# A change to a kernel

A Trainium2 kernel in Tile. Each change is traced through the code before it is run; then its result is given, and at the end why.

## The inputs

From the reference program:

~~~python
kernel_name = 'mk_pixart_resid_d1_seqx_r4_b2ca75'
~~~

The reference program's inputs, by name, type and shape:

~~~text
x: float32 [2, 1024, 256]
cond_1024: float32 [2, 256]
ctx_1024: float32 [2, 77, 256]
L0_xcond_attn1_wq: float32 [256, 1024]
L0_xcond_attn1_wk: float32 [256, 1024]
L0_xcond_attn1_wv: float32 [256, 1024]
L0_xcond_attn1_wo: float32 [1024, 256]
L0_xcond_attn1_bo: float32 [256]
L0_xcond_attn2_wq: float32 [256, 1024]
L0_xcond_attn2_wk: float32 [256, 1024]
L0_xcond_attn2_wv: float32 [256, 1024]
L0_xcond_attn2_wo: float32 [1024, 256]
L0_xcond_attn2_bo: float32 [256]
L0_xcond_ff_w1: float32 [256, 2048]
L0_xcond_ff_b1: float32 [2048]
L0_xcond_ff_w2: float32 [1024, 256]
L0_xcond_ff_b2: float32 [256]
L0_xcond_norm1_w: float32 [256, 512]
L0_xcond_norm1_b: float32 [512]
L0_xcond_norm2_w: float32 [256, 512]
L0_xcond_norm2_b: float32 [512]
L0_xcond_norm3_w: float32 [256, 512]
L0_xcond_norm3_b: float32 [512]
L0_ffn_w1: float32 [1024, 256]
L0_ffn_b1: float32 [1024]
L0_ffn_w2: float32 [256, 1024]
L0_ffn_b2: float32 [256]
~~~

## The kernel

This version passes the check below. Parts that the changes do not touch are left out, as marked.

~~~python
from contextlib import ExitStack
import concourse.bass as bass
import concourse.tile as tile
from concourse import mybir
from concourse.masks import make_identity
from concourse._compat import with_exitstack
FP = mybir.dt.float32
BF = mybir.dt.bfloat16
I32 = mybir.dt.int32
AF = mybir.ActivationFunctionType
ALU = mybir.AluOpType
AX = mybir.AxisListType
ET = mybir.EngineType
P = 128
B, S, D = 2, 1024, 256
CTX = 77
H, DH = 16, 64
NP = H // 2
INNER = H * DH
DFF = 4 * D
F = 1024
NT = B * S // P
TB = S // P
DC = D // P
# ... lines 25 to 28 left out
def block_kernel(ctx: ExitStack, tc: tile.TileContext, a: dict, out: bass.AP):
    nc = tc.nc
    PSUM = bass.MemoryType.PSUM
    def g(name):
        return a["L0_" + name]
    ps2 = ctx.enter_context(tc.tile_pool(name="ps2", bufs=2, space=PSUM))
    def two_banks(name):
        return ps2.tile([P, 1024], FP, tag="s", name=name)
    const = ctx.enter_context(tc.tile_pool(name="const", bufs=1))
    small = ctx.enter_context(tc.tile_pool(name="small", bufs=2))
    hpool = ctx.enter_context(tc.tile_pool(name="hT", bufs=2))
    w8 = ctx.enter_context(tc.tile_pool(name="w8", bufs=2))
    dram = ctx.enter_context(
        tc.tile_pool(name="dram", bufs=1, space=bass.MemoryType.DRAM)
    )
    r_sb = const.tile([P, NT, D], FP, name="r_sb")
# ... lines 45 to 47 left out
    ident_bf = const.tile([P, P], BF, name="ident_bf")
# ... lines 49 to 71 left out
    def normed(dst, src, mv, rstd, i):
        nc.vector.tensor_scalar(
            dst, src, mv[:, i, 0:1], rstd[:, i : i + 1], ALU.subtract, ALU.mult
        )
    class Norm:
        def __init__(self, n, b, xnp, tag="xn"):
            self.n, self.b, self.xnp, self.tag = n, b, xnp, tag
            self.mv = small.tile([P, TB, 2], FP, tag="mv8", name="mv")
            self.r = small.tile([P, TB], FP, tag="r8", name="r8")
            self.nm = small.tile([P, TB], FP, tag="nm8", name="nm8")
            self.xn = {}
        def stats(self, t):
            st = small.tile([P, 6], FP, tag="st6", name="st")
            nc.vector.bn_stats(st, r_sb[:, self.b * TB + t, :])
            nc.vector.bn_aggr(self.mv[:, t, :], st)
        def root(self):
            w = small.tile([P, TB], FP, tag="w8", name="w8")
            nc.vector.tensor_scalar_add(w, self.mv[:, :, 1], EPS)
            newton_rsqrt(self.r, w, TB)
# ... lines 91 to 93 left out
        def root_on_pool(self, lo, n):
            w = small.tile([P, TB], FP, tag="w8", name="w8")[:, :n]
            t = small.tile([P, TB], FP, tag="nr8", name="nr")[:, :n]
# ... lines 97 to 106 left out
        def centred(self, t):
            half = t // 4
            if t % 4 == 0:
                self.xn[half] = self.xnp.tile([P, 4, D], FP, tag=self.tag, name="xn")
            nc.scalar.activation(
                self.xn[half][:, t % 4, :], r_sb[:, self.b * TB + t, :], AF.Identity,
                bias=self.nm[:, t : t + 1], scale=self.r[:, t : t + 1],
            )
        def transposes(self, half, c, bank):
            if half == 0 and c == 0:
                self.hT = hpool.tile([P, DC, S], FP, tag="hT", name=f"h{self.n}T_{self.b}")
            for i in range(4):
                nc.tensor.transpose(
                    bank[:, i * P : (i + 1) * P],
                    self.xn[half][:, i, c * P : (c + 1) * P],
# ... lines 122 to 134 left out
    NU = B * NP * 2
    SLOTS = TB // 2
    LAG = 7
    gu_stack = ExitStack()
    gu = gu_stack.enter_context(tc.tile_pool(name="gu", bufs=2))
    with ExitStack() as sa:
        p1 = sa.enter_context(tc.tile_pool(name="self1", bufs=1))
        p2 = sa.enter_context(tc.tile_pool(name="self2", bufs=2))
        p3 = sa.enter_context(tc.tile_pool(name="self3", bufs=16))
        psx = sa.enter_context(tc.tile_pool(name="psx", bufs=1, space=PSUM))
# ... lines 145 to 147 left out
        qTs, kTs, vs, aTs, pavs, wides, mbs = {}, {}, {}, {}, {}, {}, {}
        POOL_KB = 5
        SQ = 32
        md = [dram.tile([1024], FP, name=f"md{u}") for u in range(NU)]
        td = [dram.tile([2, 1024], FP, name=f"td{u}") for u in range(NU)]
        sT, maccs, paccs, rinvs, tots, few = {}, {}, {}, {}, {}, {}
        wqs, wks, wvs, wos = {}, {}, {}, {}
        def load_pair(n):
            at = n % NP * P
            for held, w in ((wks, "wk"), (wqs, "wq")):
                held[n] = p2.tile([P, DC, P], FP, tag=w, name=w)
                nc.sync.dma_start(
                    out=held[n],
# ... lines 161 to 178 left out
        vec = p1.tile([NV, P], FP, name="vec")
# ... lines 180 to 182 left out
        ctx_sb = w8.tile([CTX, B, D], FP, tag="aT", name="ctx_sb")
# ... lines 184 to 217 left out
        def piece_bank(name):
            return psx.tile([P, 512], FP, tag="f", name=name)
# ... lines 220 to 223 left out
        def project(b, pair, which, half):
            held, w = (qTs, wqs) if which == "q" else (kTs, wks)
            at = (b, pair)
            w = w[b * NP + pair]
            if half == 0:
                pool = w8 if which == "q" else p2
                held[at] = pool.tile([P, S], FP, tag=which + "T", name=which + "T")
            pp = piece_bank("pp")
# ... lines 232 to 236 left out
            o = held[at][:, half * 512 : (half + 1) * 512]
# ... lines 238 to 241 left out
        def values(b, grp, t):
            if t == 0:
                vs[b, grp] = w8.tile([P, TB, 2 * P], FP, tag="v", name="v")
            pp = piece_bank("pv1")
# ... lines 246 to 256 left out
        def back_to_tokens(b, grp, t):
            aT = aTs[b, grp]
            last = (b, grp) == (B - 1, NP // 2 - 1)
            po = two_banks("po_last")[:, :512] if last else piece_bank("po")
# ... lines 261 to 267 left out
                    )
            rv = r_sb[:, b * TB + t : b * TB + t + 2, :]
            due.append(lambda: nc.vector.tensor_tensor(
                rv, po.rearrange("p (t d) -> p t d", d=D), rv, ALU.add
            ))
        def place(u):
            return u // (2 * NP), u // 2 % NP, u % 2
        def scores(u, kb):
            b, pair, qh = place(u)
            sc = two_banks("sc")
            for j in range(2):
                rows = slice(j * DH, (j + 1) * DH)
                nc.tensor.matmul(
                    sc[:, j * 512 : (j + 1) * 512],
                    lhsT=kTs[b, pair][rows, kb * P : (kb + 1) * P],
                    rhs=qTs[b, pair][rows, qh * 512 : (qh + 1) * 512],
                    start=True,
                    stop=True,
                )
            sT[u, kb] = p3.tile([P, 1024], FP, tag="sT", name="sT")
            return sc
        def running_max(u, kb, sc):
            if kb == 1:
                maccs[u] = p1.tile([P, 1024], FP, tag="macc", name="macc")
            if kb:
                old = sT[u, 0] if kb == 1 else maccs[u]
                nc.vector.tensor_tensor(maccs[u], old, sc, ALU.max)
        def max_turned(u):
            wides[u] = p1.tile([P, 1024], FP, tag="wide", name="wide")
            nc.vector.transpose(wides[u], maccs.pop(u))
        def max_folded(u):
            quarters = small.tile([P, 4, SQ], FP, tag="mq", name="mq")
            nc.vector.tensor_reduce(
                quarters[:, 0, :], wides[u].rearrange("p (i k) -> p i k", k=SQ), AX.X, ALU.max
            )
            for i in range(1, 4):
                nc.vector.tensor_reduce(
                    quarters[:SQ, i, :], quarters[i * SQ : (i + 1) * SQ, 0, :].unsqueeze(2),
                    AX.X, ALU.max,
                )
            col = small.tile([SQ, SQ], FP, tag="mcol", name="mcol")
            nc.vector.tensor_reduce(
                col, quarters[:SQ, :, :].rearrange("p i k -> p k i"), AX.X, ALU.max
            )
            row = small.tile([SQ, SQ], FP, tag="mrow", name="mrow")
            nc.vector.transpose(row, col)
            nc.sync.dma_start(out=md[u].rearrange("(p k) -> p k", k=SQ), in_=row)
            nc.sync.dma_start(out=wides[u], in_=md[u].partition_broadcast(P))
# ... lines 316 to 326 stand in the diff
            t = sT[u, kb]
            nc.scalar.activation(t, t, AF.Exp)
            if u == NU - 1:
                return
            if kb == 1:
                paccs[u] = p2.tile([P, 1024], FP, tag="pacc", name="pacc")
            if kb:
                old = sT[u, 0] if kb == 1 else paccs[u]
                nc.gpsimd.tensor_tensor(paccs[u], old, t, ALU.add)
        def times_v(u, kb):
            b, pair, qh = place(u)
            if kb == 0:
                pavs[u] = psx.tile([P, 512], FP, tag="av", name="pav")
            for j in range(2):
                at = pair % 2 * P + j * DH
                nc.tensor.matmul(
                    pavs[u][j * DH : (j + 1) * DH, :],
                    lhsT=vs[b, pair // 2][:, kb, at : at + DH],
                    rhs=sT[u, kb][:, j * 512 : (j + 1) * 512],
                    start=(kb == 0),
                    stop=(kb == TB - 1),
                )
            del sT[u, kb]
        def home(u):
            b, pair, qh = place(u)
            return aTs[b, pair // 2][:, pair % 2, qh * 512 : (qh + 1) * 512]
        def evacuated(u):
            b, pair, qh = place(u)
            if pair % 2 == 0 and qh == 0:
                aTs[b, pair // 2] = w8.tile([P, 2, S], FP, tag="aT", name="aT")
            nc.scalar.copy(home(u), pavs.pop(u))
        def sums_by_ones(tot, src, start, stop):
            for j in range(2):
                nc.tensor.matmul(
                    tot[j * DH : (j + 1) * DH, :512],
                    lhsT=ones[:, :DH],
                    rhs=src[:, j * 512 : (j + 1) * 512],
                    start=start,
                    stop=stop,
                )
        def sums_in_quarters(tot, src):
            for i in range(4):
                nc.tensor.matmul(
                    tot[i * SQ : (i + 1) * SQ, :256],
                    lhsT=ones[:, :SQ],
                    rhs=src[:, i * 256 : (i + 1) * 256],
                    start=True,
                    stop=True,
# ... lines 375 to 387 stand in the diff
                out=td[u][0, :].rearrange("(i n) -> i n", n=256),
                in_=rinvs[u].rearrange("(i k) n -> i k n", k=SQ)[:, 0, :256],
            )
            few[u] = small.tile([P, 8], FP, tag="few", name="few")
            nc.sync.dma_start(out=few[u], in_=td[u][0, :].rearrange("(p i) -> p i", i=8))
        def inverted_packed(u):
            t = few.pop(u)
            nc.vector.reciprocal(t, t)
            nc.sync.dma_start(out=td[u][1, :].rearrange("(p i) -> p i", i=8), in_=t)
            for j in range(2):
                nc.sync.dma_start(
                    out=rinvs[u][j * DH : (j + 1) * DH, :],
                    in_=td[u][1, j * 512 : (j + 1) * 512].partition_broadcast(DH),
                )
        def inverted(u, part):
            at = slice(part * P, (part + 1) * P)
            nc.vector.reciprocal(rinvs[u][:, at], rinvs[u][:, at])
        def normalised(u):
            nc.gpsimd.tensor_tensor(home(u), home(u), rinvs.pop(u), ALU.mult)
        h1T, mvs, rws, xns, pts = {}, {}, {}, {}, {}
        def first_stats(b, half):
            st = small.tile([P, 4, 6], FP, tag="st4", name="st")
            mv = mvs[b, half] = p1.tile([P, 4, 2], FP, tag="mv4", name="mv", bufs=4)
            rw = rws[b, half] = p1.tile([P, 3, 4], FP, tag="rw4", name="rw", bufs=4)
            for i in range(4):
                nc.vector.bn_stats(st[:, i, :], r_sb[:, b * TB + 4 * half + i, :])
                nc.vector.bn_aggr(mv[:, i, :], st[:, i, :])
            nc.vector.tensor_scalar(rw[:, 0, :], mv[:, :, 1], 1.0 + EPS, EPS * EPS, ALU.mult, ALU.add)
            nc.vector.tensor_scalar_add(rw[:, 1, :], mv[:, :, 1], EPS)
        def first_root(b, half):
            first_sqrt(b, half)
            first_inverse(b, half)
        def first_sqrt(b, half):
            rw = rws[b, half]
            nc.scalar.sqrt(rw[:, :2, :], rw[:, :2, :])
        def first_inverse(b, half):
            mv, rw = mvs[b, half], rws[b, half]
            nc.vector.reciprocal(rw[:, :2, :], rw[:, :2, :])
            nc.vector.scalar_tensor_tensor(
                rw[:, 2, :], mv[:, :, 0], -1.0, rw[:, 0, :], ALU.mult, ALU.mult
            )
        def first_xn(b, half, on_act):
            xn = xns[b, half] = p3.tile([P, 1024], FP, tag="sT", name="xn").rearrange(
                "p (i d) -> p i d", d=D
            )
            mv, rw = mvs[b, half], rws[b, half]
            for i in range(4):
                src = r_sb[:, b * TB + 4 * half + i, :]
                if on_act:
                    nc.scalar.activation(
                        xn[:, i, :], src, AF.Identity,
                        bias=rw[:, 2, i : i + 1], scale=rw[:, 0, i : i + 1],
                    )
                else:
                    normed(xn[:, i, :], src, mv, rw[:, 0, :], i)
        def first_turned(b, half):
            if b not in h1T:
                h1T[b] = hpool.tile([P, DC, S], FP, tag="hT", name=f"h1T_{b}")
            pt = pts[b, half] = two_banks("pt_ln")
            for c in range(DC):
                for i in range(4):
                    at = c * 512 + i * P
                    nc.tensor.transpose(
                        pt[:, at : at + P], xns[b, half][:, i, c * P : (c + 1) * P], ident
                    )
        def first_T(b, half):
            pt = pts.pop((b, half))
            for c in range(DC):
                nc.scalar.activation(
                    h1T[b][:, c, half * 512 : (half + 1) * 512],
                    pt[:, c * 512 : (c + 1) * 512],
# ... lines 459 to 462 left out
        def first_y(b, half):
            for i in range(4):
                v = r_sb[:, b * TB + 4 * half + i, :]
                nc.gpsimd.tensor_scalar(
                    v, v, mvs[b, half][:, i, 0:1], rws[b, half][:, 1, i : i + 1],
                    ALU.subtract, ALU.mult,
                )
        def shift_scale(n):
            pe = piece_bank("pe")
# ... lines 472 to 493 left out
        HK = H * CTX
        HALF = HK // 2
        REST = HALF - 4 * P
        KB = B * CTX
        GU = 10 * D
        gd = [dram.tile([P, DC, HK], FP, name=f"gd{b}") for b in range(B)]
        ud = [dram.tile([HK, D], FP, name=f"ud{b}") for b in range(B)]
        cT = const.tile([P, DC, B, CTX], FP, name="cT")
        cross_home = [gu.tile([P, GU], FP, tag="gu", name=f"cw{i}") for i in range(2)]
        class CrossPair:
            def __init__(self, pair):
                self.pair = pair
                home, at = cross_home[pair % 2], 0
                def part(n):
# ... lines 508 to 510 left out
                self.w = {k: part(DC * P) for k in ("wk", "wv", "wq")}
                self.g = home[:, : 2 * DC * KB]
                assert 2 * DC * KB <= at
                self.wo = part(D)
                self.kv, self.wqT = part(2 * KB), part(D)
                self.u = home[:, at - D : at - D + 2 * B * D]
                assert at + 2 * B * D - D <= GU
# ... lines 518 to 527 left out
            def keys_values(self):
                pk = piece_bank("pk2")
# ... lines 530 to 538 left out
            def queries_turned(self):
                pt = piece_bank("pt_wq")
                for c in range(DC):
                    at = slice(c * P, (c + 1) * P)
                    nc.tensor.transpose(pt[:, at], self.w["wq"][:, at], ident)
                nc.scalar.mul(self.wqT, pt[:, :D], QSCALE)
            def g_heads(self):
                pg = psx.tile([P, 1024], FP, tag="mb", name="pg")
                for c in range(DC):
                    for j in range(2):
                        rows = slice(j * DH, (j + 1) * DH)
                        nc.tensor.matmul(
                            pg[:, j * 512 + c * KB : j * 512 + (c + 1) * KB],
                            lhsT=self.wqT[rows, c * P : (c + 1) * P],
                            rhs=self.kv[rows, :KB],
                            start=True,
                            stop=True,
                        )
                nc.scalar.copy(
                    self.g.rearrange("p (j x) -> p j x", j=2),
                    pg.rearrange("p (j x) -> p j x", j=2)[:, :, : DC * KB],
                )
                gv = self.g.rearrange("p (j c b k) -> p j c b k", j=2, c=DC, b=B)
                for j in range(2):
                    at = (2 * self.pair + j) * CTX
                    for b in range(B):
                        nc.sync.dma_start(out=gd[b][:, :, at : at + CTX], in_=gv[:, j, :, b, :])
            def u_heads(self):
                pu = psx.tile([P, 1024], FP, tag="mb", name="pu2")
                for b in range(B):
                    for j in range(2):
                        rows = slice(j * DH, (j + 1) * DH)
                        nc.tensor.matmul(
                            pu[:CTX, j * 512 + b * D : j * 512 + (b + 1) * D],
                            lhsT=self.kv[rows, KB + b * CTX : KB + (b + 1) * CTX],
                            rhs=self.wo[rows, :],
                            start=True,
                            stop=True,
                        )
                nc.scalar.copy(self.u[:CTX, :], pu[:CTX, :])
                for j in range(2):
                    at = (2 * self.pair + j) * CTX
                    for b in range(B):
                        nc.sync.dma_start(
                            out=ud[b][at : at + CTX, :],
                            in_=self.u[:CTX, (j * B + b) * D : (j * B + b + 1) * D],
                        )
        def context_turned():
            pt = piece_bank("pt_c")
            for b in range(B):
                for c in range(DC):
                    at = (b * DC + c) * P
                    nc.tensor.transpose(
                        pt[:, at : at + CTX], ctx_sb[:, b, c * P : (c + 1) * P], ident[:CTX, :CTX]
                    )
            nc.scalar.copy(
                cT.rearrange("p c b k -> p b c k"),
# ... lines 596 to 606 stand in the diff
                at = half * HALF
                nc.sync.dma_start(
                    out=Us[b][:, half * 5 : half * 5 + 4, :],
                    in_=ud[b][at : at + 512, :].rearrange("(c p) d -> p c d", p=P),
                )
                nc.sync.dma_start(
# ... lines 613 to 630 stand in the diff
            scs2[n, half] = sc
        def cross_shifted(n, half):
            sc = scs2.pop((n, half))
            sv = sc.rearrange("p (i x) -> p i x", i=2)[:, :, : HB * CTX].rearrange(
                "p i (h k) -> p i h k", k=CTX
            )
            m = small.tile([P, 2, HB], FP, tag="m8", name="m8")
            nc.vector.tensor_reduce(m, sv, AX.X, ALU.max)
            prs2[n, half] = p3.tile([P, 1024], FP, tag="sT", name="pr2")
            ph = prs2[n, half][:, :HALF].rearrange("p (h k) -> p h k", k=CTX)
            nc.vector.tensor_tensor(
                ph.rearrange("p (i h) k -> p i h k", i=2),
                sv,
                m.unsqueeze(3).to_broadcast([P, 2, HB, CTX]),
                ALU.subtract,
            )
        def cross_exp(n, half):
            ph = prs2[n, half][:, :HALF]
            nc.scalar.activation(ph, ph, AF.Exp)
        def cross_divided(n, half):
            ph = prs2[n, half][:, :HALF].rearrange("p (h k) -> p h k", k=CTX)
            tot = small.tile([P, 2 * HB], FP, tag="t8", name="t8")
            nc.vector.tensor_reduce(tot, ph, AX.X, ALU.add)
            nc.vector.reciprocal(tot, tot)
            nc.gpsimd.tensor_tensor(
                ph, ph, tot.unsqueeze(2).to_broadcast([P, 2 * HB, CTX]), ALU.mult
            )
        pT2s = {}
        def cross_turned(n, part):
            pt = psx.tile([P, 1024], FP, tag="mb", name="pt_a") if part == 0 else piece_bank("pt_b")
            i, w = 0, REST if part else P
            for half in range(2):
                for c in ([4] if part else range(4)):
                    nc.tensor.transpose(
                        pt[:w, i * P : (i + 1) * P],
                        prs2[n, half][:, c * P : c * P + w],
                        ident,
                    )
                    i += 1
            t = pT2s[n, part] = p3.tile([P, 1024], FP, tag="sT", name="pT2")
            if part == 0:
                nc.scalar.copy(t[:, :512], pt[:, :512])
                nc.vector.tensor_copy(t[:, 512:], pt[:, 512:])
            else:
                nc.scalar.copy(t[:w, : 2 * P], pt[:w, : 2 * P])
                del prs2[n, 0], prs2[n, 1]
        def cross_out(n):
            b = n // TB
            po = psx.tile([P, 512], FP, tag="av", name="po2")
            for half in range(2):
                for c in range(5):
                    part, i, w = (1, half, REST) if c == 4 else (0, half * 4 + c, P)
                    nc.tensor.matmul(
                        po[:, :D],
                        lhsT=pT2s[n, part][:w, i * P : (i + 1) * P],
# ... lines 686 to 694 left out
        def norm_piece(n, b, half, c):
            bank = piece_bank("pt_n")
            norms[n, b].transposes(half, c, bank)
            norms[n, b].scaled(half, c, bank)
        def norm_begin(n, b):
            pool, tag = (p1, "xn") if (n, b) == (1, 0) else (p3, "sT")
            norms[n, b] = Norm(n, b, pool, tag)
        pieces, inner, extras = {}, {}, {}
        def at_slot(held, slot, *job):
            held.setdefault(slot, []).append(job)
        NG = B * NP // 2
        NS = NU * SLOTS
        for n in range(NG):
            b, grp = n // (NP // 2), n % (NP // 2)
            at = 4 * SLOTS * n
            for k in range(4):
                which, half = "kq"[k // 2], k % 2
                pieces[at + k if n else at + 4 + k] = (project, b, 2 * grp + 1, which, half)
                pieces[at + 28 + k if n < NG - 1 else NS + 8 + k] = (back_to_tokens, b, grp, 2 * k)
# ... lines 714 to 730 left out
        at_slot(extras, 5, add_row, TB, TB, bo1)
# ... lines 732 to 744 left out
        for t in range(TB):
# ... lines 746 to 749 left out
        at_slot(extras, first + 8, lambda: norms[1, 0].root_on_pool(0, TB))
        for k in range(4):
            at_slot(inner, first + (16, 20, 28, 32)[k], norm_piece, 1, 0, k // 2, k % 2)
        at_slot(extras, 112, load_g, 0)
        at_slot(extras, 112, load_u, 0)
        tail = {NS: [(0, 0)], NS + 1: [(0, 1)], NS + 2: [(1, 0)], NS + 3: [(1, 1)],
                NS + 4: [(2, 0)], NS + 5: [(2, 1)]}
        first_stats(0, 0)
        first_sqrt(0, 0)
        pv = piece_bank("pv")
        for i in range(24):
            nc.tensor.transpose(pv[:, P : 2 * P], ident, ident)
        nc.tensor.transpose(pv[:, :NV], vec, ident[:NV, :NV])
        first_inverse(0, 0)
        nc.vector.tensor_copy(vecT, pv[:, :NV])
        for n in range(3):
            v = vecT[:, 4 * n : 4 * n + DC]
            nc.vector.tensor_scalar_add(v, v, 1.0)
        first_xn(0, 0, True)
        first_y(0, 0)
        shift_scale(0)
        first_turned(0, 0)
        first_T(0, 0)
        first_stats(0, 1)
        first_root(0, 1)
        first_xn(0, 1, False)
        first_y(0, 1)
        project(0, 0, "k", 0)
        first_turned(0, 1)
        project(0, 0, "q", 0)
        first_T(0, 1)
        add_row(0, TB, bo1)
        due = []
        def exponentials(old):
            for at in old:
                shifted(*at)
                exponential(*at)
        def settle():
            while due:
                due.pop(0)()
        for slot in range(NS + 12):
            u, q = slot // SLOTS, slot % SLOTS
            new = [(u, 2 * q + i, scores(u, 2 * q + i)) for i in range(2)] if slot < NS else []
            for v, kb, sc in new:
                nc.scalar.copy(sT[v, kb], sc)
            v, k = (slot - LAG + 1) // SLOTS, (slot - LAG + 1) % SLOTS
            old = [(v, 2 * k + i) for i in range(2)] if 0 <= v < NU else []
            if q:
                settle()
            for job in inner.pop(slot, []):
                job[0](*job[1:])
            if q == 2 and 0 <= u - 1 < NU:
                max_placed(u - 1)
            for at in tail.get(slot, []):
                cross_scores(*at)
            fold = q == 0 and 0 <= u - 1 < NU
            if q == 2:
                for at in new:
                    running_max(*at)
            late = q == 2 and slot < NS
# ... lines 810 to 815 stand in the diff
                for at in new:
# ... lines 817 to 828 stand in the diff
                for i in range(2):
                    if w == NU - 1:
                        if k + i == 0:
                            tots[w] = piece_bank("tot_last")
                        sums_by_ones(tots[w], sT[w, 2 * k + i], k + i == 0, k == SLOTS - 1 and i == 1)
                    times_v(w, 2 * k + i)
# ... lines 835 to 850 stand in the diff
                n = slot - NS - 7
                cross_turned(n, 0)
                cross_turned(n, 1)
                cross_added(n, cross_out(n))
            if slot in pieces:
# ... lines 856 to 863 stand in the diff
                settle()
        assert not extras and not inner and max(pieces) < NS + 12
        mid, after = {}, {}
        norm_begin(1, 1)
        for t in range(TB):
            at_slot(after, (3, 3, 3, 3, 4, 4, 5, 5)[t], lambda t=t: norms[1, 1].stats(t))
            at_slot(*((after, 4), (mid, 5), (after, 6), (mid, 7))[t // 2],
                    lambda t=t: norms[1, 1].centred(t))
        at_slot(after, 3, lambda: norms[1, 1].root_on_pool(0, 4))
        at_slot(after, 5, lambda: norms[1, 1].root_on_pool(4, 4))
        for k in range(4):
            at_slot((mid, after)[k % 2], (6, 8)[k // 2], norm_piece, 1, 1, k // 2, k % 2)
            at_slot(after, 13 + k // 2, add_row, TB + 2 * k, 2, bo2)
        at_slot(after, 3, norm_begin, 2, 0)
        for t in range(TB):
            at_slot(after, 6 + t // 2, lambda t=t: norms[2, 0].stats(t))
            at_slot(*((after, 11), (mid, 12), (after, 12), (mid, 13))[t // 2],
                    lambda t=t: norms[2, 0].centred(t))
        at_slot(after, 9, lambda: norms[2, 0].root_on_pool(0, TB))
        for k in range(4):
            at_slot((mid, after)[k % 2], 13 + k // 2, norm_piece, 2, 0, k // 2, k % 2)
        ffw1 = []
        for c in range(DC):
            t = w8.tile([P, 2 * DFF], FP, tag="v", name=f"ffw1_{c}")
            nc.sync.dma_start(out=t, in_=g("xcond_ff_w1")[c * P : (c + 1) * P, :])
            ffw1.append(t)
        ffw2 = w8.tile([P, DFF // P, D], FP, tag="aT", name="ffw2")
        nc.sync.dma_start(out=ffw2, in_=g("xcond_ff_w2").rearrange("(c p) n -> p c n", p=P))
        w1T = w8.tile([P, DC, F], BF, tag="qT", name="w1T")
        w2T = w8.tile([P, F // P, D], BF, tag="qT", name="w2T")
        raws = {}
        for name in ("w1", "w2"):
            raws[name] = [
                p2.tile([P, 1024], FP, tag="kT" if name == "w1" else "pacc", name="raw")
                for _ in range(2)
            ]
            for i in range(2):
                if name == "w1":
                    src = g("ffn_w1").rearrange("(c p) d -> p c d", p=P)[:, 4 * i : 4 * i + 4, :]
                    dst = raws[name][i].rearrange("p (c d) -> p c d", d=D)
                else:
                    src = g("ffn_w2")[i * P : (i + 1) * P, :]
                    dst = raws[name][i]
                nc.sync.dma_start(out=dst, in_=src)
        sws, wqs8 = {}, {}
        parts = {}
        def ternary_sum(name, i):
            if i == 0:
                parts[name] = small.tile([P, 2], FP, tag="wpart", name="wpart")
            junk = p3.tile([P, 1024], FP, tag="sT", name="junk")
            nc.scalar.activation(
                junk, raws[name][i], AF.Abs, accum_out=parts[name][:, i : i + 1]
            )
            if i:
                nc.vector.tensor_tensor(
                    parts[name][:, 0:1], parts[name][:, 0:1], parts[name][:, 1:2], ALU.add
                )
        def ternary_scale(name):
            pm = piece_bank("pm")
            nc.tensor.matmul(
                pm[:, 0:1], lhsT=ones, rhs=parts[name][:, 0:1], start=True, stop=True
            )
            sw = sws[name] = const.tile([P, 1], FP, name="sw_" + name)
# ... lines 927 to 933 stand in the diff
                engine.tensor_scalar(t, t, -1.0, MAGIC, ALU.max, ALU.add)
            else:
                engine.tensor_scalar(t, t, parts[name], 1.0, ALU.mult, ALU.min)
        def ternary_round(name, i):
            nc.vector.tensor_scalar(
                wqs8[name][:, i * 1024 : (i + 1) * 1024], raws[name][i], MAGIC, None,
                ALU.subtract,
# ... lines 941 to 947 stand in the diff
                else:
                    at = i % 2 * F + (4 * k + i // 2) * P
                nc.tensor.transpose(pt[:, i, :], wq[:, at : at + P], ident_bf)
            if name == "w1":
                nc.scalar.copy(w1T[:, k, :], pt.rearrange("p f q -> p (f q)"))
            else:
                nc.scalar.copy(
                    w2T[:, 4 * k : 4 * k + 4, :].rearrange("p a d -> p (a d)"),
                    pt.rearrange("p f q -> p (f q)"),
                )
# ... lines 958 to 964 stand in the diff
        at_slot(after, 12, ternary_round, "w1", 0)
        for n, name, i in ((11, "w1", 1), (13, "w2", 0), (14, "w2", 1)):
            at_slot(after, n, ternary_clip, name, i, False, nc.vector)
            at_slot(after, n, ternary_clip, name, i, True, nc.vector)
            at_slot(after, n, ternary_round, name, i)
        for n in range(3, NT + 1):
            if n < NT:
                cross_scores(n, 0)
                cross_shifted(n, 0)
            for job in mid.pop(n, []):
                job[0](*job[1:])
            cross_turned(n - 1, 0)
            if n < NT:
                cross_exp(n, 0)
# ... lines 979 to 992 stand in the diff
            for job in after.pop(n, []):
                job[0](*job[1:])
        assert not mid and not after
    gu_stack.close()
    pst = ctx.enter_context(tc.tile_pool(name="pst", bufs=2, space=PSUM))
    psa = ctx.enter_context(tc.tile_pool(name="psa", bufs=2, space=PSUM))
    def bank_t(shape=(P, 512), dt=FP, name="t"):
        return pst.tile(list(shape), dt, tag="t", name=name)
    def bank_a(name="acc"):
        return psa.tile([P, 512], FP, tag="a", name=name)
    class Plan:
        LATENCY = 0.15
        MARGIN = 0.5
        def __init__(self):
            self.steps, self.rings = [], {}
        def add(self, engine, us, fn, after=(), rank=0.0, ring=None):
            self.steps.append((engine, us, fn, [s for s in after if s is not None], rank, ring))
            return len(self.steps) - 1
        def run(self, bufs):
            frees = {}
            for s, step in enumerate(self.steps):
                for a in step[3]:
                    if self.steps[a][5]:
                        frees.setdefault(a, []).append(s)
            taken = {ring: [] for ring in bufs}
            end, free = {}, dict.fromkeys(("PE", "ACT", "DVE", "POOL"), 0.0)
            left = set(range(len(self.steps)))
            def ready(s):
                engine, us, fn, after, rank, ring = self.steps[s]
                if any(a not in end for a in after):
                    return None
                need = list(after)
                if ring and len(taken[ring]) >= bufs[ring]:
                    old = frees[taken[ring][-bufs[ring]]]
                    if any(a not in end for a in old):
                        return None
                    need += old
                wait = self.MARGIN if engine == "PE" else self.LATENCY
                late = (wait * (self.steps[a][0] != engine) for a in need)
                return max([free[engine]] + [end[a] + l for a, l in zip(need, late)])
            while left:
                best = None
                for engine in free:
                    times = [
                        (ready(s), s) for s in left if self.steps[s][0] == engine
                    ]
                    times = [(t, s) for t, s in times if t is not None]
                    if times:
# ... lines 1041 to 1047 left out
                engine, us, fn, after, rank, ring = self.steps[s]
# ... lines 1049 to 1053 left out
    sw1, sw2 = sws["w1"], sws["w2"]
    with (
        tc.tile_pool(name="glu", bufs=2) as gp,
        tc.manual_schedule(engines={ET.PE, ET.DVE, ET.Activation, ET.Pool}),
    ):
# ... lines 1059 to 1072 left out
        stats3 = [
            plan.add("DVE", 0.6, lambda t=t: norm3.stats(t), rank=50 + t) for t in range(TB)
# ... lines 1075 to 1077 left out
        for t in range(TB):
# ... lines 1079 to 1097 left out
        def residual(t):
# ... lines 1099 to 1102 left out
            if at and t + 6 < NT:
                load_again(t + 6)
        pre = {}
        for t in range(0, NT, 2):
            i = t - TB
            waits = centred3[i : i + 2] if i >= 0 else []
            pre[t] = pre[t + 1] = plan.add("POOL", 2.6, lambda t=t: residual(t), waits, t)
        class Group:
# ... lines 1111 to 1114 left out
            def begin(self):
# ... lines 1116 to 1124 left out
                self.qz = gp.tile([P, 2, D], BF, tag="qz", name="qz", bufs=3)
# ... lines 1126 to 1129 left out
            def centred(self, i):
# ... lines 1131 to 1134 left out
                nc.vector.tensor_scalar(
                    self.z[:, i, :], rv, self.mv[:, i, 0:1], None, ALU.subtract
# ... lines 1137 to 1186 left out
            def times(self, i, src, scale):
                self.tmp = getattr(self, "tmp", {})
                n = src.free_size()
# ... lines 1190 to 1194 left out
            def integers(self, i, dst):
                t = self.tmp.pop((i, dst.free_size()))
                nc.vector.tensor_scalar(dst, t, MAGIC, MAGIC, ALU.add, ALU.subtract)
                if self.on_dve(i):
                    nc.vector.tensor_scalar(dst, dst, 127.0, -128.0, ALU.min, ALU.max)
            def turn_z(self):
                pt = self.pz = bank_t((P, 2, DC, P), BF, "pt_z")
                for i in range(self.n):
                    for c in range(DC):
                        nc.tensor.transpose(
                            pt[:, i, c, :], self.qz[:, i, c * P : (c + 1) * P], ident_bf
                        )
            def keep_z(self):
                self.zT = gp.tile([P, 2, DC, P], BF, tag="zT", name="zT", bufs=3)
                nc.scalar.copy(self.zT[:, : self.n], self.pz[:, : self.n])
            def inner(self, i):
                pu = self.bank[i] = two_banks("pu1")
# ... lines 1212 to 1227 left out
            def squares(self, i):
                sq = gp.tile([P, F], BF, tag="sq", name="sq", bufs=1)
# ... lines 1230 to 1236 left out
            def hidden(self, i):
                self.qh[i] = gp.tile([P, F], BF, tag="qh", name="qh", bufs=3)
                self.integers(i, self.qh[i])
            def turn_h(self, i):
                pt = self.bank[i] = bank_t((P, F // P, P), BF, "pt_q")
                for k in range(F // P):
                    nc.tensor.transpose(
                        pt[:, k, :], self.qh[i][:, k * P : (k + 1) * P], ident_bf
                    )
            def keep_h(self, i):
                self.hqT[i] = gp.tile([P, F // P, P], BF, tag="hqT", name="hqT", bufs=3)
# ... lines 1248 to 1265 left out
            def steps(self, added):
                n, add = self.n, plan.add
                r, rp, q_rank = (
                    rank.get(self.t0, usual) for rank, usual in (
# ... lines 1270 to 1328 left out
        class Piece:
# ... lines 1330 to 1334 left out
            def up(self, f):
                n, b = self.n * P, self.t0 // TB
                at0 = self.t0 % TB * P
                hT = (norms[2, 0] if b == 0 else norm3).hT
                pu = self.pu[f] = two_banks("pu")
# ... lines 1340 to 1375 left out
            def steps(self, rank, groups):
# ... lines 1377 to 1379 left out
                for f in range(FS):
                    u = add(
                        "PE", max(0.86 * n, 1.55), lambda f=f: self.up(f),
                        [first] + (turns3 if r >= TB else []), rank + f / FS, "s",
# ... lines 1384 to 1389 left out
                for k in range(n):
                    o = add(
                        "PE", 3.42, lambda k=k: self.down(k), gates + [first], rank + 1 + (k + 0.7) / max(n, 3) + DOWN.get(r, 0), "a"
# ... lines 1393 to 1429 left out
~~~

## The check

Each version is built for the chip and then run in the instruction-level simulator with its race detector on. The run must end, and the outputs must be finite and agree with the reference within bounds. A version can fail by a data race, a semaphore race, a deadlock, NaN or inf, wrong values, a read of memory that it has not written, or a refusal by the build. The simulator fills memory that was never written with NaN and refuses most reads of bytes that still belong to an earlier tile. Tile gives a tile its slot at its first write; tiles of one tag take their slots in the order in which the code first writes them, while other ready work may be reordered; a deadlock over slots is found when the kernel is built.

## Change 1, to the kernel above

~~~diff
--- before.py
+++ after.py
@@ -316,11 +316,10 @@
         def max_placed(u):
             mbs[u] = psx.tile([P, 1024], FP, tag="mb", name="mb")
             nc.scalar.copy(mbs[u], wides[u])
-            if u < NU - 1:
-                t = sT[u, POOL_KB]
-                nc.gpsimd.tensor_tensor(t, t, wides[u], ALU.subtract)
+            t = sT[u, POOL_KB]
+            nc.gpsimd.tensor_tensor(t, t, wides[u], ALU.subtract)
         def shifted(u, kb):
-            if kb == POOL_KB and u < NU - 1:
+            if kb == POOL_KB:
                 return
             nc.vector.tensor_tensor(sT[u, kb], sT[u, kb], mbs[u], ALU.subtract)
         def exponential(u, kb):
@@ -375,13 +374,10 @@
                 )
         def summed(u):
             if u in paccs:
-                tots[u] = two_banks("tot")
-                if u < NU - 2:
-                    sums_in_quarters(tots[u], paccs.pop(u))
-                else:
-                    sums_by_ones(tots[u], paccs.pop(u), True, True)
+                tots[u] = piece_bank("tot_f") if u == NU - 3 else two_banks("tot")
+                sums_in_quarters(tots[u], paccs.pop(u))
             rinvs[u] = p1.tile([P, 512], FP, tag="rinv", name="rinv")
-            n = 256 if u < NU - 2 else 512
+            n = 256 if u < NU - 1 else 512
             nc.scalar.copy(rinvs[u][:, :n], tots.pop(u)[:, :n])
         def sums_packed(u):
             nc.sync.dma_start(
@@ -596,11 +592,26 @@
                 pt.rearrange("p (b c k) -> p b c k", b=B, c=DC)[:, :, :, :CTX],
             )
         Gs, Us = {}, {}
+        HB = 4
+        PIECE = HB * CTX
         def load_g(b):
-            Gs[b] = gu.tile([P, GU], FP, tag="gu", name="G")[:, : DC * HK].rearrange(
-                "p (c k) -> p c k", c=DC
-            )
-            nc.sync.dma_start(out=Gs[b], in_=gd[b])
+            if b == 0:
+                t = gu.tile([P, GU], FP, tag="gu", name="G")
+                held = [t[:, : 8 * PIECE]]
+            else:
+                held = [
+                    p1.tile([P, 1024], FP, tag=tag, name="G1")[:, : n * PIECE]
+                    for tag, n in (("macc", 3), ("wide", 3), ("xn", 2))
+                ]
+            at = 0
+            flat = gd[b].rearrange("p c k -> p (c k)")
+            for t in held:
+                n = t.free_size()
+                nc.sync.dma_start(out=t, in_=flat[:, at : at + n])
+                Gs.setdefault(b, []).extend(
+                    t[:, k : k + PIECE] for k in range(0, n, PIECE)
+                )
+                at += n
         def load_u(b):
             Us[b] = gu.tile([P, GU], FP, tag="gu", name="U").rearrange("p (c d) -> p c d", d=D)
             for half in range(2):
@@ -613,18 +624,16 @@
                     out=Us[b][:REST, half * 5 + 4, :], in_=ud[b][at + 512 : at + HALF, :]
                 )
         norms, prs2, scs2 = {}, {}, {}
-        HB = 4
         def cross_scores(n, half):
             b, qb = n // TB, n % TB
             hT = norms[1, b].hT
             sc = two_banks("sc2")
             for i in range(2):
-                at = (half * 2 + i) * HB * CTX
                 for c in range(DC):
                     nc.tensor.matmul(
-                        sc[:, i * 512 : i * 512 + HB * CTX],
+                        sc[:, i * 512 : i * 512 + PIECE],
                         lhsT=hT[:, c, qb * P : (qb + 1) * P],
-                        rhs=Gs[b][:, c, at : at + HB * CTX],
+                        rhs=Gs[b][c * 4 + half * 2 + i],
                         start=(c == 0),
                         stop=(c == DC - 1),
                     )
@@ -810,6 +819,9 @@
             if not late:
                 exponentials(old)
             settle()
+            for at in tail.get(slot, []):
+                cross_shifted(*at)
+                cross_exp(*at)
             if fold:
                 max_turned(u - 1)
             if q != 2:
@@ -817,12 +829,9 @@
                     running_max(*at)
             if fold:
                 max_folded(u - 1)
-            for at in tail.get(slot, []):
-                cross_shifted(*at)
-                cross_exp(*at)
             for at in tail.get(slot - 1, []):
                 cross_divided(*at)
-            if q == 1 and 0 <= u - 3 < NU - 2:
+            if q == 1 and 0 <= u - 3 < NU - 1:
                 inverted_packed(u - 3)
             w, k = (slot - LAG) // SLOTS, (slot - LAG) % SLOTS
             if 0 <= w < NU:
@@ -835,16 +844,13 @@
                 if k == SLOTS - 1:
                     evacuated(w)
             if slot == NS + 6:
+                normalised(NU - 2)
                 summed(NU - 1)
                 for part in range(4):
                     inverted(NU - 1, part)
                 normalised(NU - 1)
             elif q == 2 and 0 <= u - 3 < NU - 2:
                 normalised(u - 3)
-            elif slot == NS + 5:
-                for part in range(4):
-                    inverted(NU - 2, part)
-                normalised(NU - 2)
             for job in extras.pop(slot, []):
                 job[0](*job[1:])
             if slot in (NS + 7, NS + 8):
@@ -856,8 +862,7 @@
                 pieces[slot][0](*pieces[slot][1:])
             if q == 0 and 0 <= u - 3 < NU - 1:
                 summed(u - 3)
-                if u - 3 < NU - 2:
-                    sums_packed(u - 3)
+                sums_packed(u - 3)
             if late:
                 exponentials(old)
             if slot >= NS:
@@ -927,7 +932,9 @@
             nc.vector.tensor_scalar(sw, pm[:, 0:1], 1.0 / (F * D), 1e-5, ALU.mult, ALU.max)
             inv = parts[name] = small.tile([P, 1], FP, tag="winv", name="winv")
             nc.vector.reciprocal(inv, sw)
-            wqs8[name] = p1.tile([P, 2048], BF, tag="macc" if name == "w1" else "wide", name="wq")
+            if name == "w1":
+                t = gu.tile([P, 2 * GU], BF, tag="gu", name="wq")
+                wqs8["w1"], wqs8["w2"] = t[:, :2048], t[:, 2048:4096]
         def ternary_clip(name, i, low, engine):
             t = raws[name][i]
             if low:
@@ -941,7 +948,8 @@
             )
         def ternary_turned(name, k):
             wq = wqs8[name]
-            pt = psx.tile([P, 8, P], BF, tag="f", name="pt_w")
+            pool, tag = (ps2, "s") if (name, k) == ("w2", 1) else (psx, "f")
+            pt = pool.tile([P, 8, P], BF, tag=tag, name="pt_w")
             for i in range(8):
                 if name == "w1":
                     at = i * D + k * P
@@ -958,7 +966,8 @@
         for k, name in enumerate(("w1", "w2")):
             for i in range(2):
                 at_slot(after, 7 + 2 * k + i, ternary_sum, name, i)
-                at_slot((mid, after)[i], (15, 16)[k], ternary_turned, name, i)
+                if (k, i) != (1, 1):
+                    at_slot((mid, after)[i], (15, 16)[k], ternary_turned, name, i)
             at_slot(mid, (10, 12)[k], ternary_scale, name)
         at_slot(after, 10, ternary_clip, "w1", 0, False, nc.gpsimd)
         at_slot(after, 11, ternary_clip, "w1", 0, True, nc.gpsimd)
@@ -979,14 +988,16 @@
                 cross_divided(n, 0)
                 cross_scores(n, 1)
                 cross_shifted(n, 1)
+                if n == TB // 2:
+                    load_g(1)
                 if n == TB - 1:
-                    load_g(1)
+                    load_u(1)
             cross_turned(n - 1, 1)
             if n < NT:
                 cross_exp(n, 1)
+            if n == NT:
+                ternary_turned("w2", 1)
             po = cross_out(n - 1)
-            if n - 1 == TB - 1:
-                load_u(1)
             if n < NT:
                 cross_divided(n, 1)
             cross_added(n - 1, po)
~~~

### Trace

1. The diff in order.
 - `max_placed`, `shifted`: the Pool subtract of block 5 now also runs for u = 31.
 - `summed`: u = 29 takes PSUM tag "f", the others "s"; units 29 and 30 both use quarters. The copy is 256 wide except for u = 31.
 - `load_g`: G becomes a list of 308-column pieces. b = 0 stays in "gu"; b = 1 goes to the p1 tags "macc", "wide", "xn".
 - `cross_scores`: `rhs` comes from that list.
 - Slot loop: the tail shift and exp move ahead of the max fold; `inverted_packed` and `sums_packed` bounds change, and `normalised(NU - 2)` moves to slot NS + 6.
 - Ternary: both weights go into one "gu" tile; the last turn moves ahead of `cross_out` within n = 16, and onto tag "s".
 - Cross loop: `load_g(1)` at n = 4, `load_u(1)` at n = 7.

2. Constants: NU = 32, SLOTS = 4, NS = 128, LAG = 7, NG = 8, HK = 16·77 = 1232, PIECE = 308, GU = 2560.

3. Does u = 31 get its block 5 shifted once, before its exp? `max_placed(31)` runs at slot 130 (u = 32, q = 2). sT[31, 5] was filled by the ScalarE copy at slot 126, and `wides[31]` by the broadcast DMA of the fold at slot 128. `old` is v = (slot−6)//4, so k = 2 of unit 31 falls at slot 132; there `shifted` returns early and `exponential` applies Exp. The old form subtracted `mbs`, a copy of the same `wides`. Both Pool operands are SBUF, which matters because the Trainium skill's PSUM page says GpSimd cannot touch PSUM. `times_v(31, 5)` comes at slot 133, after the exp. Shifted exactly once.

4. Does unit 29's total collide in tag "f"? `summed(29)` runs at slot 128. Pieces for n = 6 occupy slots 124 to 127, those for n = 7 end in 136 to 139, so slot 128 has no piece. The `po` made at slot 127 is read by the lambda in `due`; slot 128 calls `settle()` after the exponentials and before `summed`. The next printed "f" tile is `tot_last` at slot 131 ((131−7)//4 = 31, k = 0). `tots[29]` is read by the ScalarE copy at slot 128 already. The bank is free in both directions. `tot[i*SQ:(i+1)*SQ, :256]` fits a 512-column bank, each i being its own 32-partition quadrant with `start=True`, so no flag clears another group.

5. Does unit 30 keep a full chain? `paccs[30]` exists, since only u = 31 returns early.
 - Slot 132 (u = 33, q = 0): `summed(30)` writes rinvs[30][:, :256], then `sums_packed(30)` stores td[30][0] and loads `few`.
 - Slot 133 (q = 1, 30 < 31): `inverted_packed(30)` takes the reciprocal, stores td[30][1] and broadcasts 512 columns to each 64-row half.
 - Slot 134: `normalised(30)` pops rinvs[30].
 
 Quarter i holds columns 256i to 256i+255, so td is the flat 1024 and half j reads j·512 on, matching `home`. `evacuated(30)` is at (slot−7) = 123, slot 130, before the multiply. No stale full-width `inverted` remains for it.

6. "rinv" has bufs=1. rinvs[29]: written at slot 128, packed back at 129, consumed at 130 by the `elif` (29 < 30). rinvs[30]: written at 132, consumed at 134. rinvs[31] is written in that same slot, but `normalised(NU - 2)` is coded before `summed(NU - 1)`. No reader comes after the successor's first write. Slot 136 gives 31 < 31, false, so `summed(31)` is not repeated; neither is `inverted_packed(31)` at 137. Every pop happens once.

7. Moving the tail shift: at slot 128 `cross_scores(0, 0)` has already been emitted, so `scs2` holds its key. `prs2` takes an "sT" buffer of 16. Live then: sT[30, 2..7] is six, sT[31] eight, plus one is fifteen; `times_v(30, 2)` and `(30, 3)` follow later in that slot, as they did before the move. At slot 129 the count is 12 + 2 = 14. The ring order relative to other "sT" first writes is unaltered, since no new scores exist from slot 128 on. `cross_divided` reads the slot before, already exponentiated. Nothing waits in a cycle.

8. Piece indexing. Flat column of (c, k) is c·1232 + k. Old start: (half·2+i)·308; 1232 = 4·308, so the piece is c·4 + half·2 + i. First: 0. Middle, c = 1, half = 0, i = 1: 5. Last: 7. For b = 0 the tile is 8·308 = 2464 ≤ 2560. For b = 1: 3·308 = 924, 924, and 616, each ≤ 1024; 3+3+2 = 8 pieces, and `at` advances 924, 1848, 2464. Piece 5 lies in "wide" at 616:924, flat 1540 = 1232+308. Indices agree.

9. Who still uses those p1 slots at n = 4? "macc" ends with `max_turned(31)` at slot 128; "wide" ends with `max_placed(31)` at slot 130, including the new Pool read. "xn" belongs to `Norm(1, 0)`; the later Norms of `norm_begin` take p3 "sT"; the transposes of `Norm(1, 0)` are in `inner`, and the assertion that `inner` is empty precedes this loop. The old users of "macc" and "wide" afterwards were the ternary tiles, moved away. Reads start at `cross_scores(8, 0)`, under `Gs[1]`, filled at n = 4. gd[1] is a Tile DRAM tile, so its stores order against the three loads. Slot sizes stay 4096 bytes.

10. "gu" ring of two: cw0, cw1, G0, U0, U1, wq. U1's first write at n = 7 is coded after `cross_scores(7, 1)`, G0's last read. wq's first write is `ternary_round("w1", 0)` after n = 12, while U0's last read is `cross_out(7)` at n = 8. `cross_out(8)` at n = 9 is U1's first use. wq is 5120·2 = 10240 bytes, exactly GU·4. `w1` uses 0:2048, `w2` 2048:4096. Both names are bound at n = 10, ahead of every round. The ring order has no cycle.

11. Final turn. `ternary_round("w2", 1)` is at n = 14; the turn at n = 16 follows `cross_turned(15, 1)`. Its tile is 8·128·2 = 2048 bytes, one bank inside the two-bank "s" slot, and scores end at n = 15. Four turns still occur: w1 0 and 1 at 15, w2 0 at mid 16, w2 1 here. `gu_stack.close()` is later. All of w2T gets written before the final phase.

12. Weighing: no step leaves an unordered access, an unwritten read or a slot cycle. The riskiest new access is the b = 1 G in "macc", "wide" and "xn"; it is closed by the last users in slots up to 130 and by the `inner` assertion. Next is `rinvs[30]`, closed by `normalised(NU - 2)` standing before `summed(NU - 1)`. Left-out extras around slot 128 could touch tag "f", but nothing printed shows it. The forecast is a pass.

Verdict before the run: it passes the check (chance of passing: 88 in 100).

### Result

The version passed the check. It also gave the right result on a Trainium2 chip.

## Why change 1 passed

A near version deadlocked:

~~~text
DeadlockException: Deadlock detected!
Tile wq_6554 (needed by I-6670, InstTensorScalarPtr from kernel.py::943) is waiting for a slot of tag 'macc' of pool 'self1' (bufs=1); all of that tag's slots are held by G1_6105.
Tile pt_b_6715 (needed by I-6716, InstMatmult from kernel.py::673) is waiting for a slot of tag 'f' of pool 'psx' (bufs=1); all of that tag's slots are held by pm_6682.
If the tiles on a line above must be live at the same time, raise bufs= for their tag or give some of them another tag.
  line 1435, in kernel: with _tile.TileContext(nc) as tc:
~~~

From that version to this one:

~~~diff
--- before.py
+++ after.py
@@ -933,5 +933,7 @@
             inv = parts[name] = small.tile([P, 1], FP, tag="winv", name="winv")
             nc.vector.reciprocal(inv, sw)
-            wqs8[name] = p1.tile([P, 2048], BF, tag="macc" if name == "w1" else "wide", name="wq")
+            if name == "w1":
+                t = gu.tile([P, 2 * GU], BF, tag="gu", name="wq")
+                wqs8["w1"], wqs8["w2"] = t[:, :2048], t[:, 2048:4096]
         def ternary_clip(name, i, low, engine):
             t = raws[name][i]
~~~

The place most easily broken is the pair of `bufs=1` tags "macc" and "wide". `load_g(1)` at n == TB // 2 = 4 puts batch 1's G there. `cross_scores` reads `Gs[b][c * 4 + half * 2 + i]` for n = 8 to 15, so both tiles stay live until `cross_scores(15, 1)`.

The near version also took `wq` for "w1" from "macc". Its first write is `ternary_round("w1", 1)`, placed by `(11, "w1", 1)` after n = 11, with scores 12 to 15 still to come. The message shows `wq_6554` waiting on `G1_6105`. The write I-6670 is a VectorE instruction. `pm_6682` is likely the bank of `ternary_scale("w2")` at mid 12, whose VectorE read stands behind I-6670. `pt_b_6715` then waits for tag "f", the later scores are never reached, and G is never released.

The deciding rule comes from the message and the stated slot behaviour: a one-slot tag passes on only after its holder's last reader, and that reader may not depend on the waiting write.

Here `t = gu.tile([P, 2 * GU], BF, tag="gu", name="wq")` holds both weights. "gu" has two slots: U1 takes G0's after `cross_scores(7, 1)`, and `wq` takes U0's, last read by `cross_out(7)` at n = 8. It is 10240 bytes, like the other "gu" tiles.

The trace in hindsight. The forecast was right. Steps 9 and 10 decided it: the ternary tiles were "moved away" from "macc" and "wide", and the "gu" succession was followed to U0's last read.

Step 10 is false where it says "wq's first write is `ternary_round("w1", 0)` after n = 12": it is `ternary_round("w1", 1)` after n = 11. Its conclusion stands, since U0's last read is at n = 8.

Step 12 leaves a doubt about left-out extras on tag "f". The pass shows no deadlock or wrong value from them in this build.

To carry over. When a long-lived tile moves into a `bufs=1` tag, find the earliest scheduled first write of the tag's next tile and check that the new holder's last read does not come later behind it. Sort the job entries by slot number, since block 1 may be written before block 0.
